# A change to a kernel

A Trainium2 kernel in Tile for eight cores. Each change is traced through the code before it is run; then its result is given, and at the end why.

## The inputs

From the reference program:

~~~python
kernel_name = 'mk_seq_postln_d1_jaxref_r4_c9e7ab'
_drawn_inputs = setup_float32
def setup_float32(seed: int=0):
    np.random.seed(seed)
    _w = jnp.asarray
    def _L0_attn_setup():
        import jax, jax.numpy as jnp
        import numpy as np
        B, T, D_MODEL, D_STATE = (8, 512, 256, 64)
        key = jax.random.key(0)
        ks = jax.random.split(key, 11)
        def lecun(k, shape):
            fan_in = shape[0]
            return jax.random.normal(k, shape, jnp.float32) / jnp.sqrt(jnp.float32(fan_in))
        return {'x': jax.random.normal(ks[0], (B, T, D_MODEL), jnp.float32), 'W_in': lecun(ks[1], (D_MODEL, D_STATE)), 'b_in': jnp.zeros((D_STATE,), jnp.float32), 'W_gate': lecun(ks[2], (D_MODEL, D_MODEL)), 'b_gate': jnp.zeros((D_MODEL,), jnp.float32), 'A': lecun(ks[3], (D_STATE, D_STATE)), 'Bm': lecun(ks[4], (D_STATE, D_STATE)), 'C': lecun(ks[5], (D_MODEL, D_STATE)), 'D': lecun(ks[6], (D_MODEL, D_STATE)), 'W_out': lecun(ks[7], (D_MODEL, D_MODEL)), 'b_out': jnp.zeros((D_MODEL,), jnp.float32)}
    _L0_attn_in = _L0_attn_setup()
    def _L0_ffn_setup():
        import jax, jax.numpy as jnp
        import numpy as np
        def _binarize(w):
            alpha = jax.lax.stop_gradient(jnp.mean(jnp.abs(w), axis=1, keepdims=True))
            bw = alpha * jnp.sign(w)
            return w + jax.lax.stop_gradient(bw - w)
        key = jax.random.key(0)
        k1, k2, k3, k4, k5 = jax.random.split(key, 5)
        D, H = (256, 1024)
        x = jax.random.normal(k1, (64, 196, D), dtype=jnp.float32)
        w1 = jax.random.normal(k2, (H, D), dtype=jnp.float32) * 0.02
        b1 = jax.random.normal(k3, (H,), dtype=jnp.float32) * 0.02
        w2 = jax.random.normal(k4, (D, H), dtype=jnp.float32) * 0.02
        b2 = jax.random.normal(k5, (D,), dtype=jnp.float32) * 0.02
        return {'x': x, 'w1': w1, 'b1': b1, 'w2': w2, 'b2': b2}
    _L0_ffn_in = _L0_ffn_setup()
    _d = {'L0_attn_x': _L0_attn_in['x'], 'L0_attn_W_in': _L0_attn_in['W_in'], 'L0_attn_b_in': _L0_attn_in['b_in'], 'L0_attn_W_gate': _L0_attn_in['W_gate'], 'L0_attn_b_gate': _L0_attn_in['b_gate'], 'L0_attn_A': _L0_attn_in['A'], 'L0_attn_Bm': _L0_attn_in['Bm'], 'L0_attn_C': _L0_attn_in['C'], 'L0_attn_D': _L0_attn_in['D'], 'L0_attn_W_out': _L0_attn_in['W_out'], 'L0_attn_b_out': _L0_attn_in['b_out'], 'L0_ffn_w1': _L0_ffn_in['w1'], 'L0_ffn_b1': _L0_ffn_in['b1'], 'L0_ffn_w2': _L0_ffn_in['w2'], 'L0_ffn_b2': _L0_ffn_in['b2']}
    _x0 = _d['L0_attn_x']
    _d['L0_attn_x'] = jax.random.normal(jax.random.fold_in(jax.random.key(0), 1), (2, 4096, 256), dtype=_x0.dtype)
    del _x0
    return _d
def setup_float32(seed=0):
    import zlib
    import numpy as np
    out = dict(_drawn_inputs(seed))
    spreads = {'L0_attn_b_in': (0.0, 0.52), 'L0_attn_b_gate': (0.0, 0.727), 'L0_attn_b_out': (0.0, 0.1)}
    factors = {'L0_ffn_b1': 8.0, 'L0_ffn_b2': 2.923}
    for name, (base, spread) in spreads.items():
        noise = np.random.default_rng([zlib.crc32(name.encode()), seed]).standard_normal(out[name].shape)
        drawn = base * np.exp(spread * noise) if base else spread * noise
        out[name] = jnp.asarray(drawn.astype(out[name].dtype))
    for name, factor in factors.items():
        out[name] = (out[name] * factor).astype(out[name].dtype)
    return out
def setup_inputs():
    return {k: jnp.asarray(v).astype(jnp.bfloat16) for k, v in setup_float32(0).items()}
~~~

## The kernel

This version passes the check below.

~~~python
import ml_dtypes
import numpy as np
import concourse.bass as bass
import concourse.tile as tile
from concourse import mybir
from concourse.libnrt import PhysicalAddress, logical_to_physical_core_id
from concourse.masks import make_identity
from concourse.replica_groups import get_dma_mask_from_physical
BF = mybir.dt.bfloat16
F16 = mybir.dt.float16
F32 = mybir.dt.float32
AF = mybir.ActivationFunctionType
OP = mybir.AluOpType
AX = mybir.AxisListType
NT = 1024
L = 8
C = 128
HC = 3
WARM = 18
HALF = 64
UC = HALF + HC
EPS = 1e-5
ORDER = """
x2b4:G mP0:P av3:V S2x0:P mA0:A ga0:A av2:V S1t0:P x2b5:G mP1:P w1T01:P E1t0:V mA1:A P1:P ga1:A a2a:V mP2:P w1e01:V
S1t1:P mA2:A S2e0:P ab3:A a2b:V E1t1:V mP3:P w1T11:P mA3:A bn0:V S2x2:P ab2:A sc1:V mP4:P S11:P ab0:A S2x1:P ag0:V
ab1:A ad0:V E11:V S2e1:P pw0:G mA4:A w1e:A w2T10:P mP5:P x2b6:G w2T11:P n0:V mA5:A S2x3:P w2e10:A bn1:V mP6:P xb0:G
px0:P S2e:P sa:V mA6:A ag1:V w2e11:A cp0:V ad1:V sc2:V mP7:P P2:P pw1:G mA7:A F1_0:P bn2:V F1_1:P w2T1:P ge0:A bnd:G
tm11:V F1_2:P ge1:A n1:V w2T0:P w2e1:A qt11:G F1_3:P S12:P bn3:V ge2:A px1:P tm10:V F1_4:P ge3:A P3:P w2e0:V cp1:A
F1_5:P ag2:V qt10:G S13:P ag3:V ge4:A bmx:V E12:V F1_6:P ge5:A F2_0:P F2_1:P ge6:A F2_2:P F1_7:P ad3:V E13:V F1_8:P
F1_9:P pw3:G ge7:A F2_3:P F2_4:P ge8:A F2_5:P ad2:V E22:V F1_10:P ge9:A F2_6:P pw2:G F1_11:P ge10:A n3:V F2_7:P S2r2:P
ge11:A E23:G n2:V F2_8:P F2_9:P S2t4:V F1_12:P px2:P F1_13:P F3a0:V ge12:A F1_14:P xb3:G F2_10:P cp2:A bn4:V S2r3:P
ge13:A bnf0:V xb1:G ge14:A F1_15:P S2t5:V F1_16:P F2_11:P ge15:A F1_17:P ag4:V F2_12:P ge16:A ad4:V px3:P agf0:V
S2t6:V F2_13:P ge17:A pw4:G F1_18:P F2_14:P cp3:V F1_19:P ge18:A bn5:V F1_20:P x2b7:G F2_15:P ge19:A F2_16:P adf0:V
F1_21:P ge20:A F3a1:V F2_17:P F1_22:P pwf0:G ge21:A F2_18:P ag5:V n4:V F1_23:P ge22:A F2_19:P F1_24:P ad5:V ge23:A
F30:V F2_20:P pw5:G F1_25:P ge24:A F2_21:P bn6:V F1_26:P ge25:A F2_22:P xb4:V S0:G px4:P ge26:A F1_27:P bnf1:V xb2:G
F2_23:P F1_28:P ge27:A ag6:V F1_29:P cp4:V F2_24:P ge28:A S2t7:V F2_25:P F2_26:P ge29:A F1_30:P n5:V F1_31:P F2_27:P
ge30:A F3a2:V F2_28:P xb5:G F1_32:P ge31:A px5:P ad6:V agf1:V F2_29:P bnf2:V ge32:A F1_33:P F2_30:P pw6:G adf1:V
F1_34:P ge33:A agf2:V F1_35:P cp5:V F2_31:P ge34:A F2_32:P pwf1:G F1_36:P n6:V ge35:A F2_33:P F1_37:P F3a3:V ge36:A
F2_34:P F1_38:P ge37:A F2_35:P adf2:V bn7:V F1_39:P ge38:A pwf2:G px6:P F1_40:P F31:V ge39:A F2_36:P F2_37:P ge40:A
ag7:V F1_41:P S1:G F1_42:P ad7:V bnf3:V F2_38:P ge41:A F1_43:P pw7:G F2_39:P cp6:V ge42:A F2_40:P agf3:V F1_44:P F32:V
ge43:A F2_41:P F1_45:P ge44:A F3a4:V F1_46:P S2:G F2_42:P ge45:A F1_47:P adf3:V F1_48:P bnf4:V ge46:A pwf3:G F2_43:P
F2_44:P ge47:A n7:V F2_45:P F1_49:P ge48:A F2_46:P agf4:V F33:V F2_47:P xb7:G ge49:A F1_50:P F1_51:P F3a5:V px7:P
ge50:A F2_48:P F1_52:P S3:G ge51:A cp7:V F1_53:P adf4:V F2_49:P ge52:A bnf5:V F1_54:P pwf4:G F2_50:P ge53:A F1_55:P
F2_51:P agf5:V ge54:A F1_56:P adf5:V F1_57:P xb6:V ge55:A F2_52:P pwf5:G F34:V F1_58:P ge56:A F2_53:P F2_54:P ge57:A
F1_59:P S4:G F35:V ge58:A F1_60:P F2_55:P ge59:A F1_61:P F2_56:P S5:G F3a6:V ge60:A F1_62:P ge61:A F2_57:P F1_63:P
bnf6:V ge62:A F2_58:P F2_59:P ge63:A F2_60:P agf6:V F2_61:P F2_62:P adf6:V F2_63:P pwf6:G vap:P bnf7:V agf7:V adf7:V
F36:V pwf7:G va:V S6:G F37:V vbp:P vb:V S7:G
"""
F1TAG = ("v0", "a1", "P2") * 13 + ("v0", "a1", "P2", "v1") * 6 + ("v0",)
PAY = 0
TOL = 2.0 ** -7
BIG = 3e38
NDUMMY = 4
PIECES = tuple((i, i + 1) for i in range(L))
PB = ("P0", "P1", "P3", "v1")
PO = (0, 1, 2, 0, 1, 2, 0, 1)
def input_shard_spec():
    return {}
def kernel(tc, ins, outs):
    nc = tc.nc
    x = ins["L0_attn_x"]
    xf = x[:, :, :].rearrange("b t d -> (b t) d")
    of = outs[0][:, :, :].rearrange("b t d -> (b t) d")
    pid = nc.sync.partition_id()
    live = np.ones(8, np.float32)
    live[[0, 4]] = 0.0
    mtab = nc.inline_tensor(np.repeat(live[:, None], 64, 1))
    hal = HC * L
    ht = np.zeros((8, hal, hal + L * UC), np.float32)
    ht[:, :, 0:hal] = live[:, None, None] * np.eye(hal)
    mr = np.ones((8, 2, L, UC), np.float32)
    mr[:, 0, :, 0:HC] = live[:, None, None]
    ht[:, 0:2, hal:] = mr.reshape(8, 2, L * UC)
    htab = nc.inline_tensor(ht.astype(ml_dtypes.bfloat16))
    ftab = nc.inline_tensor(-np.eye(8, 1, dtype=np.float32))
    with tc.sbuf_pool(name="k", bufs=1) as kp, tc.psum_pool(name="ps", bufs=1) as pp, \
            tc.sbuf_pool(name="wk", bufs=4) as wk, tc.manual_schedule():
        body(tc, nc, ins, xf, of, pid, ftab, mtab, htab, kp, pp, wk)
def body(tc, nc, ins, xf, of, pid, ftab, mtab, htab, kp, pp, wk):
    def rows(nme):
        return ins[nme][:, :].rearrange("(k p) s -> p k s", p=128)
    def sb(shape, name, dt=BF):
        return kp.tile(shape, dt, name=name)
    win = sb([128, 2, 64], "win")
    w1 = sb([128, 8, 256], "w1")
    bm = sb([64, 64], "bm")
    am = sb([64, 64], "am")
    nc.scalar.dma_start(out=win[:], in_=rows("L0_attn_W_in"))
    ident = sb([128, 128], "ident")
    make_identity(nc, ident[:])
    nc.gpsimd.dma_start(out=bm[:], in_=ins["L0_attn_Bm"][:, :])
    scr = sb([128, 512], "scr")
    nc.vector.memset(scr[:], 0.0)
    hm_t = sb([128, HC * L + L * UC], "hm_t")
    nc.vector.memset(hm_t[:], 0.0)
    xh = sb([128, 256], "xh")
    nc.vector.memset(xh[:], 0.0)
    bsel = sb([128, 128], "bsel")
    nc.vector.memset(bsel[:], 0.0)
    brow = sb([128, 128], "brow")
    nc.vector.memset(brow[:], 0.0)
    pid_a = nc.scalar.partition_id()
    nc.scalar.dma_start(out=hm_t[0:HC * L, :], in_=htab[bass.ds(pid_a, 1), :, :].rearrange("o p q -> (o p) q"))
    hd = hm_t[:, 0:HC * L]
    mrow = hm_t[:, HC * L:].rearrange("p (j c) -> p j c", j=L)
    bin1 = sb([64, 1], "bin1")
    nc.gpsimd.dma_start(out=bin1[:], in_=ins["L0_attn_b_in"][:].unsqueeze(1))
    nc.gpsimd.dma_start(out=am[:], in_=ins["L0_attn_A"][:, :])
    mask = sb([64, 1], "mask", F32)
    xs = sb([128, L, 256], "xs")
    xsrc = xf[bass.ds(pid * NT, NT), :].rearrange("(p j) d -> p j d", p=128)
    hbase = ((pid + 7) % 8) * NT + (NT - HC * L)
    nc.sync.dma_start(out=xs[:, 6:8, :], in_=xsrc[:, 6:8, :])
    nc.sync.dma_start(out=xh[0:HC * L, :], in_=xf[bass.ds(hbase, HC * L), :])
    nc.sync.dma_start(out=xs[:, 0:3, :], in_=xsrc[:, 0:3, :])
    nc.sync.dma_start(out=xs[:, 3:6, :], in_=xsrc[:, 3:6, :])
    wg = sb([128, 2, 256], "wg")
    cdr = sb([128, 2, 2, 64], "cdr")
    wo = sb([128, 2, 256], "wo")
    w2 = sb([128, 2, 1024], "w2")
    bb = sb([128, 512], "bb")
    nc.sync.dma_start(out=w1[:], in_=rows("L0_ffn_w1"))
    nc.sync.dma_start(out=wg[:], in_=rows("L0_attn_W_gate"))
    nc.sync.dma_start(out=cdr[:, 0, :, :], in_=rows("L0_attn_C"))
    nc.sync.dma_start(out=cdr[:, 1, :, :], in_=rows("L0_attn_D"))
    nc.sync.dma_start(out=mask[:], in_=mtab[bass.ds(pid, 1), :].rearrange("o p -> p o"))
    nc.sync.dma_start(out=bb[:, 0:256], in_=ins["L0_attn_b_out"][:].unsqueeze(0).broadcast_to([128, 256]))
    nc.sync.dma_start(out=w2[:], in_=rows("L0_ffn_w2"))
    nc.sync.dma_start(out=wo[:], in_=rows("L0_attn_W_out"))
    nc.sync.dma_start(out=bb[:, 256:512], in_=ins["L0_ffn_b2"][:].unsqueeze(0).broadcast_to([128, 256]))
    first = sb([1, 1], "first", F32)
    nc.sync.dma_start(out=first[:], in_=ftab[bass.ds(pid, 1), :])
    nc.gpsimd.dma_start(out=brow[0:2, :], in_=ins["L0_attn_b_gate"][:].rearrange("(k p) -> k p", p=128))
    nc.gpsimd.dma_start(out=brow[2:10, :], in_=ins["L0_ffn_b1"][:].rearrange("(k p) -> k p", p=128))
    tiny = sb([128, 8], "tiny", F32)
    nc.scalar.activation(tiny[:, 0:1], scr[:, 0:1], AF.Gelu)
    bd = sb([128, 2, 128], "bd")
    nc.vector.memset(bd[:], 0.0)
    wbz = sb([128, 2, 2, 128], "wbz")
    nc.vector.memset(wbz[:], 0.0)
    cdz = sb([128, 2, 2, 256], "cdz")
    winz = sb([128, 2, 2, 128], "winz")
    nc.vector.memset(winz[:], 0.0)
    ident2 = sb([128, 128], "ident2")
    nc.gpsimd.tensor_scalar(ident2[:], ident[:], 2.0, None, OP.mult)
    dd = sb([128, 16], "dd", F32)
    nc.vector.memset(dd[:], 0.0)
    swp = sb([128, 128], "swp", F16)
    nc.gpsimd.tensor_copy(swp[:, 0:64], ident[:, 64:128])
    nc.gpsimd.tensor_copy(swp[:, 64:128], ident[:, 0:64])
    mhalf = sb([128, 2], "mhalf", F32)
    nc.vector.memset(mhalf[:], -0.5)
    warm = pp.tile([128, 512], F32, name="warm", tag="P3")
    def dummy(n, w=512):
        for _ in range(n):
            nc.tensor.matmul(warm[:, 0:w], scr[:, 0:128], scr[:, 0:w], start=True, stop=True)
    dummy(NDUMMY)
    winT = sb([64, 2, 128], "winT")
    pw = pp.tile([64, 2, 128], BF, name="pwin", tag="a0")
    for k in range(2):
        nc.tensor.transpose(pw[:, k, :], win[:, k, :], ident[:])
    nc.vector.tensor_copy(winT[:], pw[:])
    dummy(1)
    pwb = pp.tile([128, 2, 64], F32, name="pwb", tag="v0")
    for k in range(2):
        nc.tensor.matmul(pwb[:, k, :], winT[:, k, :], bm[:], start=(k == 0), stop=(k == 1), skip_group_check=True)
    for hf in range(2):
        nc.vector.tensor_copy(bd[hf * 64:hf * 64 + 64, 0, hf * 64:hf * 64 + 64], bm[:])
    dummy(1, 128)
    xT = sb([128, 2, L, C + HC], "xT")
    hx = {}
    def xtr_pe(a, b):
        hx[a] = pp.tile([128, 2, b - a, 128], BF, name="ptx", tag={6: "a0", 7: "P1", 0: "a1", 1: "v1", 3: "a0"}[a])
        for j in range(a, b):
            for k in range(2):
                nc.tensor.transpose(hx[a][:, k, j - a, :], xs[:, j, k * 128:(k + 1) * 128], ident[:])
    def xtr_ev(a, b, ev=nc.vector.tensor_copy):
        ev(xT[:, :, a:b, HC:], hx[a][:])
    for hf in range(2):
        nc.vector.tensor_copy(bsel[hf * 64:hf * 64 + 64, hf:hf + 1], bin1[:])
    nc.vector.tensor_copy(wbz[:, 0, :, 0:64], pwb[:])
    nc.scalar.copy(wbz[:, 1, :, 64:128], pwb[:])
    xtr_pe(6, 7)
    xtr_ev(6, 7)
    dummy(1, 128)
    brb = sb([128, 128], "brb")
    pbb = pp.tile([128, 128], F32, name="pbb", tag="P0")
    nc.tensor.matmul(pbb[:], bsel[:], bd[:, 0, :], start=True, stop=True)
    phx = pp.tile([128, 2, HC * L], F32, name="phx", tag="P2")
    for k in range(2):
        nc.tensor.matmul(phx[:, k, :], xh[:, k * 128:(k + 1) * 128], hd, start=(k == 0), stop=(k == 1), skip_group_check=True)
    nc.vector.tensor_copy(xT[:, :, :, 0:HC], phx[:].rearrange("p k (c j) -> p k j c", j=L))
    bi32 = sb([128, 1], "bi32", F32)
    for hf in range(2):
        nc.gpsimd.tensor_copy(bd[hf * 64:hf * 64 + 64, 1, hf * 64:hf * 64 + 64], am[:])
    nc.gpsimd.memset(cdz[:], 0.0)
    for hf in range(2):
        nc.gpsimd.tensor_copy(winz[:, hf, :, hf * 64:hf * 64 + 64], win[:])
        nc.gpsimd.tensor_copy(bi32[hf * 64:hf * 64 + 64, :], bin1[:])
    us = sb([128, L, UC], "us")
    def umm(a, b, tag):
        pu = pp.tile([128, b - a, UC], F32, name="pu", tag=tag)
        for k in range(2):
            for hf in range(2):
                nc.tensor.matmul(pu[:], winz[:, hf, k, :], xT[:, k, a:b, hf * HALF:hf * HALF + UC],
                                 start=(k == 0 and hf == 0), stop=(k == 1 and hf == 1))
        nc.vector.tensor_scalar(us[:, a:b, :], pu[:], bi32[:], None, OP.add)
    def umask(a, b):
        nc.vector.tensor_scalar(us[0:64, a:b, 0:HC], us[0:64, a:b, 0:HC], mask[0:64, :], None, OP.mult)
    hw = [sb([128, L, HALF], f"h{q}", F16) for q in range(HC + 1)]
    hm = hw[HC]
    pvt = {}
    pvl = [None] * (HC + 1)
    START = HC * L - WARM
    def vdir(q, a, b, first, tag=None):
        if first:
            pvl[q] = pp.tile([128, L, HALF], F32, name="pv", tag=tag)
        for j in range(a, b):
            pvt[q, j] = pvl[q]
        o = pvl[q][:, a:b, :]
        for k in range(2):
            for hf in range(2):
                c0 = hf * HALF + q
                nc.tensor.matmul(o, wbz[:, hf, k, :], xT[:, k, a:b, c0:c0 + HALF], start=(first and k == 0 and hf == 0), stop=False, skip_group_check=True)
        nc.tensor.matmul(o, brb[:], mrow[:, a:b, q:q + HALF], start=False, stop=False, skip_group_check=True)
    def vmm(q, a, b, first):
        tl = pp.tile([128, L, HALF], F32, name="pv", tag=f"v{q % 2}")
        for j in range(a, b):
            pvt[q, j] = tl
        nc.tensor.matmul(tl[:, a:b, :], bd[:, 0, :], us[:, a:b, q:q + HALF], start=first, stop=False, skip_group_check=True)
    def step_mm(s):
        q, j = s // L, s % L
        if s > START:
            prev = hw[(s - 1) // L][:, (s - 1) % L, :]
            nc.tensor.matmul(pvt[q, j][:, j, :], bd[:, 1, :], prev, start=False, stop=(j == L - 1), skip_group_check=True)
    def step_act(s):
        q, j = s // L, s % L
        nc.scalar.activation(hw[q][:, j, :], pvt[q, j][:, j, :], AF.Tanh)
    def step(s):
        step_mm(s)
        step_act(s)
    b32 = sb([128, 10], "b32", F32)
    cd = sb([128, 2, 2, 2, 64], "cd")
    woh = sb([128, 2, 256], "woh")
    tg = sb([128, 2, L, C], "tg")
    qx = sb([128, 2, L, C], "qx")
    x2b = sb([128, L, 256], "x2b")
    sw1T = sb([128, 2, 1024], "sw1T")
    bw2T = sb([128, 8, 256], "bw2T")
    junk = sb([128, 256], "junk")
    s1 = sb([128, 8, 256], "s1")
    s2 = sb([128, 2, 1024], "s2")
    a1 = sb([128, 8], "a1", F32)
    a2 = sb([128, 2, 4], "a2", F32)
    a2s = sb([128, 2], "a2s", F32)
    bbh = sb([128, 256], "bbh")
    Ps = [None] * 4
    def kw(tag):
        d = pp.tile([128, 512], F32, name="kw", tag=tag)
        nc.tensor.matmul(d[:], scr[:, 0:128], scr[:], start=True, stop=True)
    def f_bias():
        pbt = pp.tile([128, 10], F32, name="pbt", tag="a1")
        nc.tensor.matmul(pbt[:], brow[:], ident[:, 0:10], start=True, stop=True)
        nc.vector.tensor_scalar(b32[:, 0:2], pbt[:, 0:2], 0.5, None, OP.mult)
        nc.vector.tensor_copy(b32[:, 2:10], pbt[:, 2:10])
    def f_cdup():
        for dup in range(2):
            nc.gpsimd.tensor_copy(cd[:, :, :, dup, :], cdr[:])
    gt = {}
    def f_cd(i):
        if i == 0:
            gt["c"] = pp.tile([128, 2, 256], BF, name="pc", tag="a1")
        pc = gt["c"]
        for m in range(2):
            nc.tensor.transpose(pc[:, i, m * 128:m * 128 + 128], cd[:, i, m, :, :].rearrange("p a s -> p (a s)"), ident[:])
        if i == 0:
            return
        for hf in range(2):
            nc.vector.tensor_copy(cdz[hf * 64:hf * 64 + 64, :, hf, :], pc[hf * 64:hf * 64 + 64, :, :])
    def f_gate(g, m, k, tag):
        gs = slice(g * 4, g * 4 + 4)
        if k == 0:
            gt[g, m] = pp.tile([128, 4, C], F32, name="pg", tag=tag)
        nc.tensor.matmul(gt[g, m][:], wg[:, k, m * 128:m * 128 + 128], xT[:, k, gs, HC:], start=(k == 0), stop=(k == 1))
    def f_gact(g, m, h):
        js = slice(g * 4 + h * 2, g * 4 + h * 2 + 2)
        nc.scalar.activation(tg[:, m, js, :], gt[g, m][:, h * 2:h * 2 + 2, :], AF.Tanh, bias=b32[:, m:m + 1], scale=0.5)
    tm = sb([128, 2, L, C], "tm")
    def f_tm(g, m):
        gs = slice(g * 4, g * 4 + 4)
        nc.vector.tensor_scalar(tm[:, m, gs, :], tg[:, m, gs, :], -1.0, 1.0, OP.mult, OP.add)
    def f_qt(g, m):
        gs = slice(g * 4, g * 4 + 4)
        nc.gpsimd.tensor_tensor(qx[:, m, gs, :], tm[:, m, gs, :], xT[:, m, gs, HC:], OP.mult)
    def f_qx(g, m):
        f_tm(g, m)
        f_qt(g, m)
    def f_x2b(j, eng=nc.gpsimd):
        eng.tensor_tensor(x2b[:, j, :], xs[:, j, :], bbh[:], OP.add)
    def f_woh():
        nc.vector.tensor_scalar(woh[:], wo[:], 0.5, None, OP.mult)
    def f_P(p, ms=(0, 1)):
        if ms[0] == 0:
            Ps[p] = pp.tile([128, 2, 2, 128], F32, name="P", tag=PB[p])
        for m in ms:
            for hf in range(2):
                nc.tensor.matmul(Ps[p][:, m, :, hf * 64:hf * 64 + 64], cdz[:, 1, hf, m * 128:m * 128 + 128],
                                 us[:, 2 * p:2 * p + 2, HC:], start=(m == 0 and hf == 0), stop=False, skip_group_check=True)
    def f_sgn(dst, src):
        nc.vector.tensor_scalar(dst, src, BIG, 1.0, OP.mult, OP.min)
    def f_scale1(a, b):
        for t in range(a, b):
            nc.vector.tensor_scalar(s1[:, t, :], s1[:, t, :], -1.0, a1[:, t:t + 1], OP.max, OP.mult)
    def f_abs1s(t):
        nc.scalar.activation(junk[:], w1[:, t, :], AF.Abs, scale=1.0 / 256, accum_out=a1[:, t:t + 1])
    def f_abs2(k, t):
        nc.scalar.activation(junk[:], w2[:, k, t * 256:t * 256 + 256], AF.Abs, scale=1.0 / 1024, accum_out=a2[:, k, t:t + 1])
    def f_abs2v(t):
        nc.vector.tensor_reduce(a2[:, 1, t:t + 1], w2[:, 1, t * 256:t * 256 + 256], AX.X, OP.add, apply_absolute_value=True)
    def f_a2(k):
        nc.vector.tensor_reduce(a2s[:, k:k + 1], a2[:, k, :], AX.X, OP.add)
    def f_a2b():
        nc.vector.tensor_scalar(a2s[:, 1:2], a2s[:, 1:2], 1.0 / 1024, None, OP.mult)
    def f_scale2(k):
        nc.vector.tensor_scalar(s2[:, k, :], s2[:, k, :], -1.0, a2s[:, k:k + 1], OP.max, OP.mult)
    w1p = {}
    def f_w1T(k, hh, tag, ts=range(4)):
        if ts[0] == 0:
            w1p[k, hh] = pp.tile([128, 4, 128], BF, name="pw", tag=tag)
        pw = w1p[k, hh]
        for t in ts:
            nc.tensor.transpose(pw[:, t, :], s1[:, hh * 4 + t, k * 128:k * 128 + 128], ident[:])
    def f_abs1v(t):
        nc.vector.tensor_reduce(a1[:, t:t + 1], w1[:, t, :], AX.X, OP.add, apply_absolute_value=True)
        nc.vector.tensor_scalar(a1[:, t:t + 1], a1[:, t:t + 1], 1.0 / 256, None, OP.mult)
    def f_w1e(k, hh, ev=nc.vector.tensor_copy):
        ev(sw1T[:, k, hh * 512:hh * 512 + 512].rearrange("p (t f) -> p t f", t=4), w1p[k, hh][:])
    def f_w2T(k, hh, tag):
        pw = pp.tile([128, 4, 128], BF, name="pw", tag=tag)
        for t in range(4):
            nc.tensor.transpose(pw[:, t, :], s2[:, k, (hh * 4 + t) * 128:(hh * 4 + t) * 128 + 128], ident[:])
        w1p[2 + k, hh] = pw
    def f_w2e(k, hh, ev=nc.vector.tensor_copy):
        ev(bw2T[:, hh * 4:hh * 4 + 4, k * 128:k * 128 + 128], w1p[2 + k, hh][:])
    def f_bb():
        nc.vector.tensor_scalar(bbh[:], bb[:, 0:256], 0.5, None, OP.mult)
    fill = {s: [] for s in range(START, (HC + 1) * L)}
    def at(s, f, *a):
        fill[START + s].append(lambda: f(*a))
    for t, s in zip((0, 1, 2, 4, 5, 6, 7), (5, 6, 7, 8, 11, 14, 15)):
        at(s, f_abs1s, t)
    at(2, vdir, 1, 1, 3, True, "v1")
    at(3, vdir, 1, 6, 8, True, "P3")
    at(3, vdir, 1, 3, 6, False)
    at(2, f_cdup)
    at(4, umm, 3, 6, "P0")
    at(5, umm, 6, 8, "P2")
    at(5, f_bias)
    at(5, f_sgn, s1[:], w1[:])
    at(6, umm, 0, 3, "P0")
    at(6, umask, 0, 8)
    at(6, f_bb)
    at(7, f_gate, 0, 0, 0, "P1")
    at(7, f_abs1v, 3)
    at(8, f_gate, 0, 0, 1, "P1")
    at(8, f_cd, 0)
    at(9, vmm, 2, 0, 8, True)
    at(9, f_cd, 1)
    at(8, f_scale1, 0, 4)
    at(9, f_gact, 0, 0, 0)
    at(10, f_gact, 0, 0, 1)
    at(10, f_gate, 0, 1, 0, "P2")
    at(10, f_sgn, s2[:], w2[:])
    at(11, f_gate, 0, 1, 1, "P2")
    at(11, f_w1T, 0, 0, "a0", (0, 1))
    at(11, f_qx, 0, 0)
    at(12, f_gact, 0, 1, 0)
    at(12, f_gate, 1, 0, 0, "P1")
    at(12, f_w1T, 0, 0, "a0", (2, 3))
    at(12, f_w1e, 0, 0)
    at(13, f_gact, 0, 1, 1)
    at(13, f_gate, 1, 0, 1, "P1")
    at(13, f_P, 0, (0,))
    at(14, f_gate, 1, 1, 0, "P2")
    at(14, f_P, 0, (1,))
    at(14, f_qx, 0, 1)
    at(14, f_woh)
    at(14, f_abs2v, 0)
    at(15, f_gate, 1, 1, 1, "P2")
    at(15, f_w1T, 1, 0, "a1", (0, 1))
    at(15, f_abs2v, 1)
    at(16, f_gact, 1, 0, 0)
    at(16, vmm, 3, 0, 8, True)
    at(16, f_w1T, 1, 0, "a1", (2, 3))
    at(16, f_w1e, 1, 0)
    at(16, f_scale1, 4, 8)
    at(17, f_gact, 1, 0, 1)
    at(17, kw, "a0")
    for j in range(4):
        at((6, 7, 8, 9)[j], f_x2b, j)
    x1 = sb([128, L, 256], "x1")
    x1b = sb([128, L, 256], "x1b")
    x1T = sb([128, 2, L, 128], "x1T")
    evs = [sb([128, 8, (b - a) * 256 + (4 if a == PAY else 0)], f"ev{a}") for a, b in PIECES]
    T = {"n": 0}
    NP = len(PIECES)
    def stat(key):
        st = wk.tile([128, 6], F32, name="st", bufs=16)
        mv = wk.tile([128, 2], F32, name="mv", bufs=16)
        rs = wk.tile([128, 1], F32, name="rs", bufs=16)
        T["st", key] = st, mv, rs
    def bn(key):
        stat(key)
        nc.vector.bn_stats(T["st", key][0][:], T["src", key])
    def ag(key):
        st, mv, _ = T["st", key]
        nc.vector.bn_aggr(mv[:], st[:])
    def ad(key):
        _, mv, rs = T["st", key]
        nc.vector.tensor_scalar(rs[:], mv[:, 1:2], EPS, None, OP.add)
    def pw(key):
        rs = T["st", key][2]
        nc.gpsimd.tensor_tensor(rs[:], rs[:], mhalf[:, 0:1], OP.pow)
    def norm(dst, key, eng):
        _, mv, rs = T["st", key]
        eng.tensor_scalar(dst, T["src", key], mv[:, 0:1], rs[:], OP.subtract, OP.mult)
    def stats(key, src):
        T["src", key] = src
        bn(key)
        ag(key)
        ad(key)
        pw(key)
    def S1(p):
        j = 2 * p
        for m in range(2):
            for hf in range(2):
                nc.tensor.matmul(Ps[p][:, m, :, hf * 64:hf * 64 + 64], cdz[:, 0, hf, m * 128:m * 128 + 128],
                                 hm[:, j:j + 2, :], start=False, stop=(m == 1 and hf == 1), skip_group_check=True)
    def E1(p):
        e = wk.tile([128, 2, 2, 128], BF, name="e")
        nc.vector.scalar_tensor_tensor(e[:], tg[:, :, 2 * p:2 * p + 2, :], 1.0, Ps[p][:], OP.add, OP.mult)
        T["e", p] = e
    def E2(p, eng=None):
        (eng or nc.vector).tensor_tensor(T["e", p][:], T["e", p][:], qx[:, :, 2 * p:2 * p + 2, :], OP.add)
    r0 = {}
    def S1t(i):
        for m in range(2):
            for hf in range(2):
                nc.tensor.matmul(Ps[0][:, m, i, hf * 64:hf * 64 + 64], cdz[:, 0, hf, m * 128:m * 128 + 128],
                                 hm[:, i, :], start=False, stop=(i == 1 and m == 1 and hf == 1), skip_group_check=True)
    def E1t(i):
        if i == 0:
            T["e", 0] = wk.tile([128, 2, 2, 128], BF, name="e")
        nc.vector.scalar_tensor_tensor(T["e", 0][:, :, i, :], tg[:, :, i, :], 1.0, Ps[0][:, :, i, :], OP.add, OP.mult)
    def S2x(j):
        if j == 2:
            r1 = pp.tile([128, 2, 256], F32, name="r1", tag="a0")
            r0[2], r0[3] = r1[:, 0, :], r1[:, 1, :]
        elif j < 2:
            r0[j] = pp.tile([128, 256], F32, name="r0", tag=("v0", "P0")[j])[:]
        nc.tensor.matmul(PR(j), ident2[:], x2b[:, j, :], start=(j < 3), stop=False, skip_group_check=True)
        for k in range(2):
            nc.tensor.matmul(PR(j), qx[:, k, j, :], woh[:, k, :], start=False, stop=False, skip_group_check=True)
    def S2e(j):
        for k in range(2):
            nc.tensor.matmul(PR(j), T["e", j // 2][:, k, j % 2, :], woh[:, k, :], start=False, stop=(j != 2 and k == 1), skip_group_check=True)
    def PR(j):
        if j < 4:
            return r0[j]
        return Ps[j // 2][:, j % 2, :, :].rearrange("p a b -> p (a b)")
    def S2r(p, i):
        for k in range(2):
            nc.tensor.matmul(PR(2 * p + i), T["e", p][:, k, i, :], woh[:, k, :], start=(i == 0 and k == 0),
                             stop=(i == 1 and k == 1), skip_group_check=True)
    def S2t(j):
        sm = wk.tile([128, 256], F32, name="sm", bufs=4)
        nc.vector.scalar_tensor_tensor(sm[:], x2b[:, j, :], 2.0, PR(j), OP.mult, OP.add)
        T["src", j] = sm[:]
    def S3b(j, eng):
        eng.tensor_tensor(x1b[:, j, :], x1[:, j, :], bb[:, 256:512], OP.add)
    def px(j, tag):
        T["px", j] = pp.tile([128, 2, 128], BF, name="px", tag=tag)
        for k in range(2):
            nc.tensor.transpose(T["px", j][:, k, :], x1[:, j, k * 128:k * 128 + 128], ident[:])
    def cp(j, ev):
        ev(x1T[:, :, j, :], T["px", j][:])
    def F1m(i, t):
        T["ph", i, t] = ph = pp.tile([128, 128], F32, name="ph", tag=F1TAG[8 * i + t])
        for k in range(2):
            nc.tensor.matmul(ph[:], sw1T[:, k, t * 128:t * 128 + 128], x1T[:, k, i, :], start=(k == 0), stop=(k == 1))
    def F1g(i, t):
        if t == 0:
            T["ge", i] = wk.tile([128, 8, 128], BF, name="ge", bufs=3)
        nc.scalar.activation(T["ge", i][:, t, :], T["ph", i, t][:], AF.Gelu, bias=b32[:, 2 + t:3 + t])
    def F2(i, t):
        po = T.get(("po", i))
        if t == 0:
            po = T["po", i] = pp.tile([128, 256], F32, name="po", tag=PB[PO[i]])
            if i == NP - 1:
                nc.tensor.matmul(po[:], ident[:], x1b[:, i, :], start=True, stop=False, skip_group_check=True)
        nc.tensor.matmul(po[:], T["ge", i][:, t, :], bw2T[:, t, :], start=(t == 0 and i < NP - 1), stop=(t == 7), skip_group_check=True)
    def F3a(i):
        sm = wk.tile([128, 256], F32, name="sm2", bufs=7)
        nc.vector.tensor_tensor(sm[:], T["po", i][:], x1b[:, i, :], OP.add)
        T["src", ("f", i)] = sm[:]
    root0 = pid == 0
    def send(cc, i):
        a, b = PIECES[i]
        ev = evs[i]
        for arm in tc.SwitchCoreId([mybir.EngineType.Pool], n=128):
            r = arm.logical % 8
            def phys(rank):
                return logical_to_physical_core_id(arm.logical - r + rank, arm.node_id_4)
            root = phys(0)
            pa = PhysicalAddress.from_phys(root)
            if r == 0:
                cc.wait_entry_barrier(synchronizes=[ev[:]])
                tot = sum(bin(get_dma_mask_from_physical(phys(s), root)).count("1") for s in range(1, 8))
                cc.wait_inc(cc.sems[i], tot, acquire=[ev[:]])
            else:
                cc.remote_dma(ev[:, r, :], ev[:, 0, :], remote_sem=cc.sems[i], pid=pa.pnc, routing_id=pa.rid,
                              dma_engine_mask=get_dma_mask_from_physical(int(arm) % 128, root))
        dst = of.rearrange("(s p j) d -> p s (j d)", s=8, p=128)[:, :, a * 256:b * 256]
        nc.sync.dma_start(out=dst, in_=ev[:, :, 0:(b - a) * 256], cond=root0)
    pay = evs[[a for a, b in PIECES].index(PAY)][:, :, -4:].bitcast(F16)
    nc.gpsimd.memset(pay, 0.0)
    gap = sb([128, HALF - 1], "gap", F16)
    sw = sb([128, 8], "sw", F16)
    dm = sb([128, 1], "dm", BF)
    flag = sb([1, 1], "flag", F32)
    flagi = sb([1, 1], "flagi", mybir.dt.int32)
    def boundary():
        nc.gpsimd.tensor_tensor(gap[:], hw[HC - 1][:, L - 1, 1:HALF], hm[:, L - 1, 0:HALF - 1], OP.subtract)
        nc.gpsimd.tensor_copy(pay[:, 0, 1:2], hm[:, L - 1, HALF - 1:HALF])
        nc.gpsimd.tensor_copy(pay[:, 0, 2:3], hw[HC - 1][:, L - 1, 0:1])
    def boundary_max():
        nc.vector.tensor_reduce(pay[:, 0, 0:1], gap[:], AX.X, OP.max, apply_absolute_value=True)
    def verdict_p():
        T["psw"] = pp.tile([128, 8], F32, name="psw", tag="a0")
        nc.tensor.matmul(T["psw"][:], swp[:], pay[:, :, 2], start=True, stop=True)
    def verdict_a():
        psw = T["psw"]
        nc.vector.tensor_copy(dd[:, 0:8], pay[:, :, 0])
        nc.vector.tensor_tensor(dd[0:64, 8:16], pay[0:64, :, 1], psw[0:64, :], OP.subtract)
        for a, b in ((0, 3), (4, 7)):
            nc.vector.tensor_tensor(dd[64:128, 8 + a:8 + b], pay[64:128, a:b, 1], psw[64:128, a + 1:b + 1], OP.subtract)
        nc.vector.tensor_reduce(dm[:], dd[:], AX.X, OP.max, apply_absolute_value=True)
    def verdict_q():
        T["pdm"] = pp.tile([1, 128], BF, name="pdm", tag="a0")
        nc.tensor.transpose(T["pdm"][:], dm[:], ident[:])
    def verdict_b():
        nc.vector.tensor_reduce(flag[:], T["pdm"][:], AX.X, OP.max)
        nc.vector.tensor_scalar(flag[:], flag[:], TOL, None, OP.is_le)
        nc.vector.tensor_scalar(flag[:], flag[:], -1.0, first[:], OP.add, OP.mult)
        nc.vector.tensor_copy(flagi[:], flag[:])
    def exact():
        xq = sb([128, 2, 256], "xq")
        xqT = sb([128, 2, 2, 128], "xqT")
        uq = sb([128, 128], "uq")
        hq = sb([128, 129], "hq", F16)
        tq = sb([128, 2, 128], "tq")
        eq = sb([128, 2, 128], "eq")
        mq = sb([128, 2, 128], "mq")
        xb = sb([128, 256], "xb")
        y1 = sb([128, 256], "y1")
        y1T = sb([128, 2, 128], "y1T")
        gq = sb([128, 8, 128], "gq")
        yo = sb([128, 2, 256], "yo")
        sq = sb([128, 6], "sq", F32)
        vq = sb([128, 2], "vq", F32)
        rq = sb([128, 1], "rq", F32)
        def ln(dst, src):
            nc.vector.bn_stats(sq[:], src)
            nc.vector.bn_aggr(vq[:], sq[:])
            nc.vector.tensor_scalar(rq[:], vq[:, 1:2], EPS, None, OP.add)
            nc.gpsimd.tensor_tensor(rq[:], rq[:], mhalf[:, 0:1], OP.pow)
            nc.vector.tensor_scalar(dst, src, vq[:, 0:1], rq[:], OP.subtract, OP.mult)
        nc.vector.memset(hq[:], 0.0)
        with tc.For_i(0, 4096, 128) as i:
            for hf in range(2):
                nc.sync.dma_start(out=xq[:, hf, :], in_=xf[bass.ds(i + hf * 4096, 128), :])
            px = pp.tile([128, 2, 2, 128], BF, name="qpx", tag="a0")
            for k in range(2):
                for hf in range(2):
                    nc.tensor.transpose(px[:, k, hf, :], xq[:, hf, k * 128:k * 128 + 128], ident[:])
            nc.vector.tensor_copy(xqT[:], px[:])
            pu = pp.tile([128, 128], F32, name="qpu", tag="a1")
            for k in range(2):
                for hf in range(2):
                    nc.tensor.matmul(pu[:], winz[:, hf, k, :], xqT[:, k, hf, :],
                                     start=(k == 0 and hf == 0), stop=(k == 1 and hf == 1))
            nc.vector.tensor_scalar(uq[:], pu[:], bi32[:], None, OP.add)
            pv = pp.tile([128, 128], F32, name="qpv", tag="v0")
            nc.tensor.matmul(pv[:], bd[:, 0, :], uq[:], start=True, stop=False, skip_group_check=True)
            for t in range(128):
                nc.tensor.matmul(pv[:, t:t + 1], bd[:, 1, :], hq[:, t:t + 1], start=False, stop=(t == 127), skip_group_check=True)
                nc.scalar.activation(hq[:, t + 1:t + 2], pv[:, t:t + 1], AF.Tanh)
            for hf in range(2):
                pg = pp.tile([128, 2, 128], F32, name="qpg", tag="P0")
                pd = pp.tile([128, 2, 128], F32, name="qpd", tag="P1")
                for m in range(2):
                    ms = slice(m * 128, m * 128 + 128)
                    for k in range(2):
                        nc.tensor.matmul(pg[:, m, :], wg[:, k, ms], xqT[:, k, hf, :], start=(k == 0), stop=(k == 1))
                    nc.scalar.activation(tq[:, m, :], pg[:, m, :], AF.Tanh, bias=b32[:, m:m + 1], scale=0.5)
                    nc.tensor.matmul(pd[:, m, :], cdz[:, 1, hf, ms], uq[:], start=True, stop=False)
                    nc.tensor.matmul(pd[:, m, :], cdz[:, 0, hf, ms], hq[:, 1:129], start=False, stop=True)
                nc.vector.scalar_tensor_tensor(eq[:], tq[:], 1.0, pd[:], OP.add, OP.mult)
                nc.vector.scalar_tensor_tensor(mq[:], tq[:], -1.0, xqT[:, :, hf, :], OP.add, OP.mult)
                nc.vector.tensor_tensor(eq[:], eq[:], mq[:], OP.subtract)
                nc.vector.tensor_tensor(xb[:], xq[:, hf, :], bbh[:], OP.add)
                pr = pp.tile([128, 256], F32, name="qpr", tag="P2")
                nc.tensor.matmul(pr[:], ident2[:], xb[:], start=True, stop=False)
                for k in range(2):
                    nc.tensor.matmul(pr[:], eq[:, k, :], woh[:, k, :], start=False, stop=(k == 1))
                ln(y1[:], pr[:])
                py = pp.tile([128, 2, 128], BF, name="qpy", tag="a0")
                for k in range(2):
                    nc.tensor.transpose(py[:, k, :], y1[:, k * 128:k * 128 + 128], ident[:])
                nc.vector.tensor_copy(y1T[:], py[:])
                for t in range(8):
                    ph = pp.tile([128, 128], F32, name="qph", tag=("v1", "P3")[t % 2])
                    for k in range(2):
                        nc.tensor.matmul(ph[:], sw1T[:, k, t * 128:t * 128 + 128], y1T[:, k, :], start=(k == 0), stop=(k == 1))
                    nc.scalar.activation(gq[:, t, :], ph[:], AF.Gelu, bias=b32[:, 2 + t:3 + t])
                nc.vector.tensor_tensor(xb[:], y1[:], bb[:, 256:512], OP.add)
                po = pp.tile([128, 256], F32, name="qpo", tag="P2")
                nc.tensor.matmul(po[:], ident[:], xb[:], start=True, stop=False)
                for t in range(8):
                    nc.tensor.matmul(po[:], gq[:, t, :], bw2T[:, t, :], start=False, stop=(t == 7))
                ln(yo[:, hf, :], po[:])
                nc.sync.dma_start(out=of[bass.ds(i + hf * 4096, 128), :], in_=yo[:, hf, :])
            nc.vector.tensor_copy(hq[:, 0:1], hq[:, 128:129])
    nc.scalar.copy(brb[:], pbb[:])
    xtr_pe(7, 8)
    xtr_ev(7, 8, nc.scalar.copy)
    dummy(2, 128)
    vdir(0, 6, 7, True, "v0")
    step(START)
    xtr_pe(0, 1)
    xtr_ev(0, 1)
    vdir(0, 7, 8, True, "P0")
    xtr_pe(1, 3)
    xtr_ev(1, 3)
    step(START + 1)
    vdir(1, 0, 1, True, "P1")
    xtr_pe(3, 6)
    xtr_ev(3, 6)
    for s in range(START + 1, HC * L):
        if s > START + 1:
            step(s)
        for f in fill[s]:
            f()
    with tc.collective(replica_groups=[list(range(8))], shared_outs=[e[:] for e in evs], sems=NP) as cc:
        base = HC * L
        AC, VC = nc.scalar.copy, nc.vector.tensor_copy
        ops = {}
        P, A, V, G = "P", "A", "V", "G"
        TG = [5.0 + 2.15 * i for i in range(NP + 3)]
        def op(nm, alt, key, fn, *deps, ready=0.0):
            ops[nm] = (alt, key, ready, deps, fn)
        CP = {A: .264, V: .198}
        for k in range(L):
            op(f"mP{k}", {P: .033}, -5 + .5 * k, lambda e, k=k: step_mm(base + k), *((f"mA{k - 1}",) if k else ()), ready=.05)
            op(f"mA{k}", {A: .104}, -5 + .5 * k, lambda e, k=k: step_act(base + k), f"mP{k}")
        for k in range(2):
            op(f"ga{k}", {A: .358}, .5 * k, lambda e, k=k: f_gact(1, 1, k))
        for k in range(4):
            op(f"ab{k}", {A: .4}, 1 + .5 * k, lambda e, k=k: f_abs2(0, k))
        op("P1", {P: .264}, 1.0, lambda e: f_P(1), ready=.4)
        op("av2", {V: .335}, .3, lambda e: f_abs2v(2))
        op("av3", {V: .335}, .4, lambda e: f_abs2v(3))
        op("tm10", {V: .202}, .5, lambda e: f_tm(1, 0), ready=.38)
        op("qt10", {G: 1.107}, 1.0, lambda e: f_qt(1, 0), "tm10")
        op("tm11", {V: .202}, 3.0, lambda e: f_tm(1, 1), "ga0", "ga1")
        op("qt11", {G: 1.107}, 5.0, lambda e: f_qt(1, 1), "tm11")
        for j in range(4, 8):
            op(f"x2b{j}", {G: .623, V: .2}, .1 * j, lambda e, j=j: f_x2b(j, EG[e]))
        op("a2a", {V: .073}, 2.5, lambda e: f_a2(1), "av2", "av3")
        op("a2b", {V: .069}, 2.5, lambda e: f_a2b(), "a2a")
        op("sc1", {V: .396}, 2.6, lambda e: f_scale2(1), "a2b")
        op("S1t0", {P: .132}, 0, lambda e: S1t(0), "mA0")
        op("E1t0", {V: .335}, 0, lambda e: E1t(0), "S1t0")
        op("S2x0", {P: .393}, .5, lambda e: S2x(0), ready=.2)
        op("S2e0", {P: .262}, .5, lambda e: S2e(0), "E1t0", "S2x0")
        op("S1t1", {P: .132}, .5, lambda e: S1t(1), "mA1", "E1t0", "S1t0")
        op("E1t1", {V: .335}, .8, lambda e: E1t(1), "S1t1")
        op("S2x1", {P: .393}, 1.0, lambda e: S2x(1), "E1t1")
        op("S2e1", {P: .262}, 1.5, lambda e: S2e(1), "S2x1")
        op("w1T01", {P: .264}, 1.0, lambda e: f_w1T(0, 1, "a0"), ready=.35)
        op("w1e01", {V: .331, A: .478}, 2.0, lambda e: f_w1e(0, 1, EV[e]), "w1T01")
        op("w1T11", {P: .264}, 1.5, lambda e: f_w1T(1, 1, "P2"), "ga0", "ga1")
        op("w1e", {V: .331, A: .478}, 4.0, lambda e: f_w1e(1, 1, EV[e]), "w1T11")
        op("w2T10", {P: .264}, 3.0, lambda e: f_w2T(1, 0, "P3"), "sc1")
        op("w2e10", {A: .478, V: .331}, 4.0, lambda e: f_w2e(1, 0, EV[e]), "w2T10")
        op("w2T11", {P: .264}, 3.2, lambda e: f_w2T(1, 1, "a1"), "sc1")
        op("w2e11", {A: .478, V: .331}, 4.2, lambda e: f_w2e(1, 1, EV[e]), "w2T11")
        op("S11", {P: .264}, 4, lambda e: S1(1), "mA3", "P1")
        op("S2x2", {P: .393}, 4.0, lambda e: S2x(2), "w1e01")
        op("S2x3", {P: .393}, 4.5, lambda e: S2x(3), "S2x2")
        def bn_src(j):
            if j < 4:
                T["src", j] = PR(j)
            bn(j)
        def chain(n, key, w, *deps):
            op(f"bn{n}", {V: .335}, w, lambda e: bn_src(key) if type(key) is int else bn(key), *deps)
            op(f"ag{n}", {V: .075}, w + .1, lambda e: ag(key), f"bn{n}")
            op(f"ad{n}", {V: .069}, w + .2, lambda e: ad(key), f"ag{n}")
            op(f"pw{n}", {G: .505}, w + .3, lambda e: pw(key), f"ad{n}")
        CP = {A: .264, V: .198}
        chain(0, 0, 1.0, "S2e0")
        op("n0", {V: .452}, 2.0, lambda e: norm(x1[:, 0, :], 0, nc.vector), "pw0")
        op("px0", {P: .132}, 2.5, lambda e: px(0, "v0"), "n0")
        op("cp0", CP, 2.8, lambda e: cp(0, EV[e]), "px0")
        chain(1, 1, 2.0, "S2e1")
        op("n1", {V: .452}, 4.0, lambda e: norm(x1[:, 1, :], 1, nc.vector), "pw1")
        op("px1", {P: .132}, TG[1] - .8, lambda e: px(1, "P0"), "n1")
        op("cp1", CP, TG[1] - .4, lambda e: cp(1, EV[e]), "px1")
        op("E11", {V: .602}, 1.2, lambda e: E1(1), "S11")
        op("S2e", {P: .524}, TG[2] - 3.5, lambda e: (S2e(2), S2e(3)), "E11", "S2x3")
        op("sa", {V: .073}, 2.0, lambda e: f_a2(0), "ab0", "ab1", "ab2", "ab3")
        op("sc2", {V: .396}, 2.0, lambda e: f_scale2(0), "sa")
        op("w2T0", {P: .264}, 2.5, lambda e: f_w2T(0, 0, "P1"), "sc2", "E11")
        op("w2T1", {P: .264}, 2.6, lambda e: f_w2T(0, 1, "v1"), "sc2", "mA7")
        op("w2e0", {A: .478, V: .331}, TG[1] - .8, lambda e: f_w2e(0, 0, EV[e]), "w2T0")
        op("w2e1", {A: .478, V: .331}, TG[1] - .7, lambda e: f_w2e(0, 1, EV[e]), "w2T1")
        op("P2", {P: .264}, TG[4] - 7, lambda e: f_P(2), "w2e10")
        op("S12", {P: .264}, TG[4] - 7, lambda e: S1(2), "P2", "mA5")
        op("P3", {P: .264}, TG[6] - 9, lambda e: f_P(3), "w2e1")
        op("S13", {P: .264}, TG[6] - 9, lambda e: S1(3), "P3", "mA7")
        for p in (2, 3):
            w = TG[2 * p]
            op(f"E1{p}", {V: .602}, w - 5.5, lambda e, p=p: E1(p), f"S1{p}")
            op(f"E2{p}", {V: .335, G: 1.107}, w - 5, lambda e, p=p: E2(p, EG[e]), f"E1{p}", "qt10", "qt11")
            op(f"S2r{p}", {P: .524}, w - 4.5, lambda e, p=p: (S2r(p, 0), S2r(p, 1)), f"E2{p}")
        for j in range(2, NP):
            if j > 3:
                op(f"S2t{j}", {V: .335}, TG[j] - 3.2, lambda e, j=j: S2t(j), f"S2r{j // 2}", f"x2b{j}")
            chain(j, j, TG[j] - 2.8, "S2e" if j < 4 else f"S2t{j}")
            op(f"n{j}", {V: .452 if j < 4 else .323}, TG[j] - 1.2, lambda e, j=j: norm(x1[:, j, :], j, nc.vector), f"pw{j}")
            op(f"px{j}", {P: .132}, TG[j] - .8, lambda e, j=j: px(j, "a0"), f"n{j}", *(("n3",) if j == 2 else (f"cp{j - 1}",)))
            op(f"cp{j}", CP, TG[j] - .5, lambda e, j=j: cp(j, EV[e]), f"px{j}")
        for j in range(NP):
            op(f"xb{j}", {G: .623, V: .2}, TG[j] + (3.0 if j < NP - 1 else 0), lambda e, j=j: S3b(j, EG[e]), f"n{j}")
        op("bnd", {G: .51}, TG[2], lambda e: boundary(), "mA7")
        op("bmx", {V: .134}, TG[2] + 2, lambda e: boundary_max(), "bnd")
        seq = [(i, t) for i in range(NP) for t in range(8)]
        for n, (i, t) in enumerate(seq):
            d = [f"cp{i}"] + ([f"ge{max(q for q in range(n) if F1TAG[q] == F1TAG[n])}"] if F1TAG[n] in F1TAG[:n] else ["S2t6", "S2t7"] if F1TAG[n] == "v1" else ["w2e11"] if F1TAG[n] == "a1" else ["w1e"] if F1TAG[n] == "P2" else []) + (["w1e"] if n > 3 else ["w1e01"] if n == 0 else [])
            d += [f"F1_{n - 1}"] if n else []
            op(f"F1_{n}", {P: .132}, TG[i] + t * .26, lambda e, i=i, t=t: F1m(i, t), *d)
            d = [f"F1_{n}"] + ([f"ge{n - 1}"] if n else []) + ([f"F2_{n - 17}"] if n > 16 else [])
            op(f"ge{n}", {A: .251}, TG[i] + t * .26, lambda e, i=i, t=t: F1g(i, t), *d)
            d = [f"ge{n}"] + ([f"F2_{n - 1}"] if n else [])
            if t == 0:
                d += {0: ["cp1", "w2e0", "w2e1", "w2e10", "w2e11"], 1: ["w2e0"], 2: ["S2t4", "S2t5"], 3: ["F3a0"], 4: ["F3a1"],
                      5: ["F3a2"], 6: ["F3a3"], 7: ["F3a4", "xb7"]}[i]
            op(f"F2_{n}", {P: .131 if n < 56 or t else .262}, TG[i + 1] + t * .26, lambda e, i=i, t=t: F2(i, t), *d)
        def f7():
            T["src", ("f", 7)] = T["po", 7][:]
            bn(("f", 7))
        for i in range(NP):
            w = TG[i] + 4.2 + (3 if i < 3 else 0)
            if i < NP - 1:
                op(f"F3a{i}", {V: .335}, w, lambda e, i=i: F3a(i), f"F2_{8 * i + 7}", f"xb{i}")
                chain(f"f{i}", ("f", i), w + .1, f"F3a{i}")
            else:
                chain(f"f{i}", ("f", i), w + .1, f"F2_{8 * i + 7}")
                ops[f"bnf{i}"] = ops[f"bnf{i}"][0:4] + (lambda e: f7(),)
            op(f"F3{i}", {V: .323 if i < NP - 1 else .452}, w + .3,
               lambda e, i=i: norm(evs[i][:, 0, 0:256], ("f", i), nc.vector), f"pwf{i}")
            op(f"S{i}", {G: .3}, w + .4, lambda e, i=i: send(cc, i), f"F3{i}", *(("bmx",) if i == PAY else ()),
               *((f"S{i - 1}",) if i else ()), *(("pwf7",) if i == NP - 2 else ()))
        op("vap", {P: .05}, TG[7] + 1, lambda e: verdict_p(), "S0", "cp7", ready=21.0)
        op("va", {V: .506}, TG[7] + 2, lambda e: verdict_a(), "vap")
        op("vbp", {P: .07}, TG[7] + 3, lambda e: verdict_q(), "va")
        op("vb", {V: .8}, TG[7] + 5, lambda e: verdict_b(), "vbp", "adf7")
        EV = {A: AC, V: VC}
        EG = {G: nc.gpsimd, V: nc.vector}
        for word in ORDER.split():
            nm, e = word.split(":")
            ops[nm][4](e)
        assert len(ORDER.split()) == len(ops)
    with tc.If(nc.values_load(flagi[:], min_val=0, max_val=1) != 0):
        exact()
~~~

## The check

Each version is built for the chip and then run in the instruction-level simulator with its race detector on. The run must end, and the outputs must be finite and agree with the reference within bounds. A version can fail by a data race, a semaphore race, a deadlock, NaN or inf, wrong values, a read of memory that it has not written, or a refusal by the build. The simulator fills memory that was never written with NaN and refuses most reads of bytes that still belong to an earlier tile. Tile gives a tile its slot at its first write; tiles of one tag take their slots in the order in which the code first writes them, while other ready work may be reordered; a deadlock over slots is found when the kernel is built.

## Change 1, to the kernel above

~~~diff
--- before.py
+++ after.py
@@ -170,7 +170,7 @@
     xT = sb([128, 2, L, C + HC], "xT")
     hx = {}
     def xtr_pe(a, b):
-        hx[a] = pp.tile([128, 2, b - a, 128], BF, name="ptx", tag={6: "a0", 7: "P1", 0: "a1", 1: "v1", 3: "a0"}[a])
+        hx[a] = pp.tile([128, 2, b - a, 128], BF, name="ptx", tag={6: "a0", 7: "P1", 0: "a1", 1: "P2", 2: "v1", 3: "P3", 4: "a0"}[a])
         for j in range(a, b):
             for k in range(2):
                 nc.tensor.transpose(hx[a][:, k, j - a, :], xs[:, j, k * 128:(k + 1) * 128], ident[:])
@@ -224,7 +224,9 @@
                 nc.tensor.matmul(o, wbz[:, hf, k, :], xT[:, k, a:b, c0:c0 + HALF], start=(first and k == 0 and hf == 0), stop=False, skip_group_check=True)
         nc.tensor.matmul(o, brb[:], mrow[:, a:b, q:q + HALF], start=False, stop=False, skip_group_check=True)
     def vmm(q, a, b, first):
-        tl = pp.tile([128, L, HALF], F32, name="pv", tag=f"v{q % 2}")
+        if first:
+            pvl[q] = pp.tile([128, L, HALF], F32, name="pv", tag=f"v{q % 2}")
+        tl = pvl[q]
         for j in range(a, b):
             pvt[q, j] = tl
         nc.tensor.matmul(tl[:, a:b, :], bd[:, 0, :], us[:, a:b, q:q + HALF], start=first, stop=False, skip_group_check=True)
@@ -259,7 +261,7 @@
         d = pp.tile([128, 512], F32, name="kw", tag=tag)
         nc.tensor.matmul(d[:], scr[:, 0:128], scr[:], start=True, stop=True)
     def f_bias():
-        pbt = pp.tile([128, 10], F32, name="pbt", tag="a1")
+        pbt = pp.tile([128, 10], F32, name="pbt", tag="v1")
         nc.tensor.matmul(pbt[:], brow[:], ident[:, 0:10], start=True, stop=True)
         nc.vector.tensor_scalar(b32[:, 0:2], pbt[:, 0:2], 0.5, None, OP.mult)
         nc.vector.tensor_copy(b32[:, 2:10], pbt[:, 2:10])
@@ -347,36 +349,43 @@
     fill = {s: [] for s in range(START, (HC + 1) * L)}
     def at(s, f, *a):
         fill[START + s].append(lambda: f(*a))
-    for t, s in zip((0, 1, 2, 4, 5, 6, 7), (5, 6, 7, 8, 11, 14, 15)):
+    for t, s in zip((0, 1, 2, 4, 5, 6, 7), (5, 6, 7, 8, 9, 14, 15)):
         at(s, f_abs1s, t)
-    at(2, vdir, 1, 1, 3, True, "v1")
+    at(2, vdir, 1, 1, 2, True, "a1")
+    at(2, xtr_pe, 3, 4)
+    at(2, xtr_ev, 3, 4)
+    at(2, vdir, 1, 2, 3, False)
+    at(2, xtr_pe, 4, 6)
+    at(2, xtr_ev, 4, 6)
     at(3, vdir, 1, 6, 8, True, "P3")
-    at(3, vdir, 1, 3, 6, False)
+    at(4, vdir, 1, 3, 6, False)
     at(2, f_cdup)
-    at(4, umm, 3, 6, "P0")
-    at(5, umm, 6, 8, "P2")
-    at(5, f_bias)
+    at(5, umm, 0, 3, "P0")
     at(5, f_sgn, s1[:], w1[:])
-    at(6, umm, 0, 3, "P0")
-    at(6, umask, 0, 8)
-    at(6, f_bb)
-    at(7, f_gate, 0, 0, 0, "P1")
-    at(7, f_abs1v, 3)
-    at(8, f_gate, 0, 0, 1, "P1")
+    at(6, umm, 3, 6, "P2")
+    at(6, umask, 0, 6)
+    at(7, umm, 6, 8, "P0")
+    at(7, umask, 6, 8)
+    at(7, f_bias)
+    at(7, f_bb)
+    at(8, f_gate, 0, 0, 0, "P1")
+    at(8, vmm, 2, 0, 4, True)
     at(8, f_cd, 0)
-    at(9, vmm, 2, 0, 8, True)
-    at(9, f_cd, 1)
-    at(8, f_scale1, 0, 4)
-    at(9, f_gact, 0, 0, 0)
-    at(10, f_gact, 0, 0, 1)
+    at(8, f_abs1v, 3)
+    at(9, f_gate, 0, 0, 1, "P1")
+    at(9, vmm, 2, 4, 8, False)
+    at(9, f_scale1, 0, 4)
     at(10, f_gate, 0, 1, 0, "P2")
-    at(10, f_sgn, s2[:], w2[:])
+    at(10, f_cd, 1)
+    at(10, f_gact, 0, 0, 0)
+    at(11, f_gact, 0, 0, 1)
     at(11, f_gate, 0, 1, 1, "P2")
     at(11, f_w1T, 0, 0, "a0", (0, 1))
-    at(11, f_qx, 0, 0)
+    at(11, f_sgn, s2[:], w2[:])
     at(12, f_gact, 0, 1, 0)
     at(12, f_gate, 1, 0, 0, "P1")
     at(12, f_w1T, 0, 0, "a0", (2, 3))
+    at(12, f_qx, 0, 0)
     at(12, f_w1e, 0, 0)
     at(13, f_gact, 0, 1, 1)
     at(13, f_gate, 1, 0, 1, "P1")
@@ -395,7 +404,6 @@
     at(16, f_w1e, 1, 0)
     at(16, f_scale1, 4, 8)
     at(17, f_gact, 1, 0, 1)
-    at(17, kw, "a0")
     for j in range(4):
         at((6, 7, 8, 9)[j], f_x2b, j)
     x1 = sb([128, L, 256], "x1")
@@ -640,12 +648,12 @@
     xtr_pe(0, 1)
     xtr_ev(0, 1)
     vdir(0, 7, 8, True, "P0")
-    xtr_pe(1, 3)
-    xtr_ev(1, 3)
+    xtr_pe(1, 2)
+    xtr_ev(1, 2)
     step(START + 1)
+    xtr_pe(2, 3)
+    xtr_ev(2, 3)
     vdir(1, 0, 1, True, "P1")
-    xtr_pe(3, 6)
-    xtr_ev(3, 6)
     for s in range(START + 1, HC * L):
         if s > START + 1:
             step(s)
~~~

### Trace

1. The hunks in order.
 - `xtr_pe`: tag map for the `ptx` PSUM tiles becomes 6:a0, 7:P1, 0:a1, 1:P2, 2:v1, 3:P3, 4:a0.
 - `vmm`: a tile is made only when `first`, kept in `pvl[q]`; tag `v{q % 2}`.
 - `f_bias`: `pbt` moves from tag a1 to v1.
 - `at(...)` table: `f_abs1s(5)` moves from 11 to 9; the `vdir` pieces for q=1 are recut (a1 and P3); transposes 3:4 and 4:6 go into slot 2; `umm`, `umask`, `f_bias`, `f_bb`, gates, `f_cd`, `vmm`, `f_scale1`, `f_sgn(s2)` and `f_qx` are moved.
 - `at(17, kw, "a0")` is removed.
 - Prologue: `xtr` 1:3 and 3:6 become 1:2 and 2:3; 2:3 follows `step(START + 1)`.

2. Slots. `START = HC * L - WARM` = 24 - 18 = 6, so `at(s)` appends to `fill[6 + s]`. The loop runs `s` = 7..23: `step(s)` except at 7, then `fill[s]` in append order. Slot 2 is `fill[8]`, after step 8; slot 17 is `fill[23]`, the last.

3. Does every tag pass from old tile to new only after the old tile's last reader in the code?
 - P3: `warm` is last written by `dummy(2, 128)` before `vdir(0, 6, 7, ...)`; `ptx` 3:4 is written and copied out in `fill[8]`; the q=1 tile starts in `fill[9]`.
 - a0: `pwin`, `ptx` 6:7, `ptx` 4:6 (2*2*128*2 = 1024 bytes, within a 2 KiB bank), then `f_w1T(0, 0)` in `fill[17]`, copied out in `fill[18]`, then `w1T01`.
 - a1: `ptx` 0:1, then the q=1 tile from `fill[8]`, last read by step 10; `f_cd` begins in `fill[14]` and its copy is in `fill[16]`; `f_w1T(1, 0)` begins in `fill[21]`.
 - P2: `phx`, `ptx` 1:2, `umm(3, 6)` in `fill[12]`, gate (0,1) from `fill[16]`, read in `fill[18]` and `fill[19]`, gate (1,1) in `fill[20]`.
 - v1: `ptx` 2:3, `pbt` in `fill[13]`, `vmm(3)` in `fill[22]`.
 - P0: `pbb`, the j=7 tile of q=0 (step 7), `umm(0, 3)` in `fill[11]`, `umm(6, 8)` in `fill[13]`, `f_P(0)` in `fill[19]`.
 - P1: `ptx` 7:8, `vdir(1, 0, 1)` (step 8), gate (0,0) from `fill[14]`, read in `fill[16]` and `fill[17]`, gate (1,0) in `fill[18]`.
 No old tile is touched after its successor's first write, so no slot cycle shows.

4. Are the recut accumulations sound? `vdir(1, 1, 2, True, "a1")` starts with `start=True`, then `vdir(1, 2, 3, False)` writes other columns of that bank. The Trainium skill's PSUM page says a first matmul clears the bits of the whole bank in its quadrants, and a later one without the flag overwrites where the bit is clear. So columns of j=2 begin fresh. P3 is the same: 6:8 first in `fill[9]`, 3:6 in `fill[10]`, before step 11. `pvl[1]` is the a1 tile for 2:3 and the P3 tile for 3:6, and `pvt` keeps each.
 For `vmm(2, 0, 4, True)` in `fill[14]` and `vmm(2, 4, 8, False)` in `fill[15]`, `tl = pvl[q]` names the same v0 tile; 4:8 begins on cleared bits, and step 16 follows `fill[15]`. `vmm(3, 0, 8, True)` makes its own tile. This closes.

5. Is each `xT` and `us` column written before use? j=0 and j=1 are copied before step 7 and j=2 after it; `vdir(1, 1, 2)` and `vdir(1, 2, 3)` are in `fill[8]`. j=3 and j=4:6 are copied in `fill[8]`, before `vdir(1, 3, 6)` in `fill[10]`. `umm` covers 0:3 in `fill[11]`, 3:6 in `fill[12]`, 6:8 in `fill[13]`. `umask(0, 6)` follows the second in `fill[12]`, and `umask(6, 8)` the third. `vmm` for q=2 starts in `fill[14]`. All are ordered by the code.

6. Weights and gates. `a1` columns 0, 1, 2 come in slots 5, 6, 7, and column 3 by `f_abs1v` in slot 8; `f_scale1(0, 4)` is in slot 9, after `f_sgn` in slot 5. Columns 4 to 7 come in slots 8, 9, 14, 15, before `f_scale1(4, 8)` in slot 16. `b32` is written in slot 7 and first read by `f_gact` in slot 10. `f_qx(0, 0)` in slot 12 follows `f_gact(0, 0, 1)` in slot 11. `f_cd(1)` in slot 10 fills `cdz` before `f_P(0)` in slots 13 and 14. `f_sgn` on `s2` in slot 11 precedes `f_scale2`. These close.

7. Does the moved `f_bb` still precede the readers of `bbh`? `f_bb` is `nc.vector.tensor_scalar(bbh[:], bb[:, 0:256], 0.5, None, OP.mult)`, the only writer of `bbh` in the code. It is now `at(7, f_bb)`, that is `fill[13]`.
 The reader in the `at` table is `eng.tensor_tensor(x2b[:, j, :], xs[:, j, :], bbh[:], OP.add)`, and its placement is unchanged: `at((6, 7, 8, 9)[j], f_x2b, j)`. With j=0 it is in slot 6, `fill[12]`. Before the change both were in slot 6, with `f_bb` appended earlier.
 Now at `s` = 12 the GpSimd addition reads `bbh` for j=0, and only at `s` = 13 does VectorE write it. For j=1, slot 7, the `f_bb` append precedes the `f_x2b` append, so j=1, 2, 3 are sound.

8. Could anything rescue the j=0 read? `sb([128, 256], "bbh")` allocates but writes nothing, no memset touches it, and the load goes to `bb`, another tile. Dependencies follow from the order of accesses in the code: at the read there is no earlier write to depend on, so the later `f_bb` can only be held behind the read. The read therefore takes bytes never written in this tile on every schedule; indeed the tile has no slot from a first write yet.
 If the read were let through, NaN would enter `x2b[:, 0, :]`, then `S2x(0)` through `ident2`, then the first layer norm and the output of row group 0.

9. Remaining places. Removing `kw` removes an unread write to a0 and no wait that others depend on. Engines and memories are unchanged: the new transposes write bf16 PSUM tiles from SBUF, and the `vector.tensor_copy` evacuations go PSUM to SBUF. SBUF use does not grow.

10. Weighing. The tag chains, accumulation bits and other moved producers close. The one certain fault is the read of `bbh` in `f_x2b(0)` one slot before `f_bb`; it is independent of timing. The first symptom should be the refusal of a read of unwritten memory, with NaN in the output as its later form.

Verdict before the run: it reads memory that it has not written, or goes out of bounds (chance of passing: 3 in 100).

### Result

The version read memory that it had not written, or went out of bounds.

~~~text
concourse.bass_interp.WorkerFailure: Worker process crashed during simulation: 1 (exit code 1), 2 (exit code 1), 3 (exit code 1), 4 (exit code 1), 5 (exit code 1), 6 (exit code 1), 7 (exit code 1), 8 (exit code 1)
Worker 1 raised RuntimeError: Attempt to read data for sbuf tensor bbh_240 (id: 57) accessed memory that's uninitialized
(The other workers' errors are in this exception's `raised`, and on stderr.)
~~~

## Trying a fix

Steps 7 and 8 found this fault: worker 1's uninitialized read of `bbh_240` is `f_x2b(0)` in slot 6, before `at(7, f_bb)`. The write must precede the first addition; restoring that line's slot 6 serves all four readers and leaves their placement alone.

~~~diff
--- before.py
+++ after.py
@@ -368,5 +368,5 @@
     at(7, umask, 6, 8)
     at(7, f_bias)
-    at(7, f_bb)
+    at(6, f_bb)
     at(8, f_gate, 0, 0, 0, "P1")
     at(8, vmm, 2, 0, 4, True)
~~~

`f_bb` is again appended to `fill[12]` ahead of `f_x2b(0)`, so the GpSimd addition waits for a real VectorE write, and `bb` was loaded in the prologue. No tile, tag or byte count changes. The remaining risk is a second fault hidden behind the early crash, in the recut PSUM tiles or the split `vmm`; the tag chains and accumulation starts recounted in steps 3 and 4 hold, so that risk looks small. Chance of passing: 93 in 100.

The patched version passed the check.

The pass confirms that the `bbh` read was the failing version's only fault that the check finds; the patched version was not run on a chip. The patch cures it: `f_bb` is emitted before `f_x2b(0)`, as the addition needs. The try counts four readers, which are only those of the `at` table: `x2b4` to `x2b7` in `ORDER` and `exact()` read `bbh` too, all emitted later, so the patch serves them as well. It gives up the move of `f_bb` to slot 7. Moving `f_x2b(0)` to slot 7 instead is another place. The other hunks passed together, so none is proven alone.

## Why change 1 failed

Tile takes dependencies from accesses already traced, so a read waits only for writes that the code has emitted before it; a later write of the same bytes can only be held behind the read. Before the change `f_bb` and `f_x2b(0)` shared a slot, and the order of their `at` calls protected the read.

A chip would be harmed too: nothing in the code makes the half bias present at that read, so `x2b[:, 0, :]` would take whatever bytes stood there, and `S2x(0)` would carry them into row group 0 (not run).

The trace in hindsight. The forecast before the change's run was right. Steps 7 and 8 decided it, and both hold. Step 8 speaks of NaN only for the case that the read is let through; the simulator refused the read, as step 10 ranked first. Step 3 leaves v0 out of its list, but its conclusion holds there too: `pwb` is copied out before `vdir(0, 6, 7, True, "v0")`, and that tile is read by step 6, before `vmm` for q=2 in `fill[14]`. The patched version keeps the recut tiles and accumulations, and its pass settles the doubts about them for the simulator.

To carry over. When a schedule table's entries are moved, compare each moved write with the slot of every read that needs it, also reads listed in an unchanged loop elsewhere, and each moved read with the slots of the writes it needs, because Tile orders a read only behind writes that the code has already emitted.
